# A change to a kernel

A Trainium2 kernel in raw Bass. Each change is traced through the code before it is run; then its result is given, and at the end why.

## The inputs

The reference program's inputs, by name, type and shape:

~~~text
x: float32 [3125, 256]
src: int32 [103125]
dst: int32 [103125]
edge_attr_64: float32 [103125, 64]
edge_type_6: int32 [103125]
edge_weight1: float32 [103125, 1]
node_type_3: int32 [3125]
L0_gnn_Wk: float32 [3, 256, 256]
L0_gnn_bk: float32 [3, 256]
L0_gnn_Wq: float32 [3, 256, 256]
L0_gnn_bq: float32 [3, 256]
L0_gnn_Wv: float32 [3, 256, 256]
L0_gnn_bv: float32 [3, 256]
L0_gnn_Wa: float32 [3, 256, 256]
L0_gnn_ba: float32 [3, 256]
L0_gnn_rel_pri: float32 [6, 4]
L0_gnn_rel_att: float32 [6, 4, 64, 64]
L0_gnn_rel_msg: float32 [6, 4, 64, 64]
L0_gnn_skip: float32 [3]
L0_gnn_ln_g: float32 [3, 256]
L0_gnn_ln_b: float32 [3, 256]
L1_gnn_W_node: float32 [256, 128]
L1_gnn_b_node: float32 [128]
L1_gnn_W_edge: float32 [256, 128]
L1_gnn_b_edge: float32 [128]
L1_gnn_W_mlp: float32 [128, 256]
L1_gnn_b_mlp: float32 [256]
L2_gnn_W1: float32 [320, 256]
L2_gnn_b1: float32 [256]
L2_gnn_W2: float32 [256, 256]
L2_gnn_b2: float32 [256]
L2_gnn_Wg: float32 [320, 256]
L2_gnn_bg: float32 [256]
L2_gnn_gamma: float32 [256]
L2_gnn_beta: float32 [256]
L3_gnn_W1: float32 [256, 256]
L3_gnn_a_src1: float32 [8, 32]
L3_gnn_a_dst1: float32 [8, 32]
L3_gnn_b1: float32 [256]
L3_gnn_W2: float32 [256, 256]
L3_gnn_a_src2: float32 [8, 32]
L3_gnn_a_dst2: float32 [8, 32]
L3_gnn_b2: float32 [256]
~~~

## The kernel

This version passes the check below. Parts that the changes do not touch are left out, as marked.

~~~python
from contextlib import ExitStack
# ... lines 2 to 7 stand in the diff
ALU = mybir.AluOpType
ACT = mybir.ActivationFunctionType
AX = mybir.AxisListType
P = 128
D = 256
SLOTS = 8
SUPER = P * SLOTS
TYPES = 3
RELS = 6
H0 = 4
H3 = 8
DE = 64
U = 3
HW3 = D // H3 + 1
GAT_W = D + H3
MSG_W = GAT_W + H3 + 1
RAISE = 2.0 ** 100
ACC_W = D + 8
FAR = 8192.0
BIG = 1e30
NQ = 104
OPEN = P - NQ
UT = 2
KV_W = 2 * D + 8
SUM_W = D + RELS
ROUND = 1.5 * 2.0 ** 23
START = 16
LN_EPS = 1e-5
def ds(i, n):
    return bass.ds(i, n)
# ... lines 38 to 49 left out
def gnn(nc, a, out, n_nodes, n_edges):
    NPAD = a["x"].shape[0]
    EPAD = P * a["src"].shape[1]
    NB = NPAD // P
# ... lines 54 to 61 left out
    T_LANES = 2 * UT * H0 * RELS
    top = ExitStack()
    early = ExitStack()
    def sb(ctx, name, shape, dt=F32):
        return ctx.enter_context(nc.sbuf_tensor(name, shape, dt))
    def ps(ctx, name, shape):
        return ctx.enter_context(nc.psum_tensor(name, shape, F32))
# ... lines 69 to 93 left out
        def sb(self, name, shape, dt=F32):
            return sb(self.ctx, self.tag + name, shape, dt)
        def ps(self, name, shape):
            return ps(self.ctx, self.tag + name, shape)
# ... lines 98 to 102 left out
    type_rows_table = dram("type_rows_table", [TYPES, NPAD])
# ... lines 104 to 111 left out
    rstd = sb(top, "rstd", [P, NB])
    nmr = sb(top, "nmr", [P, NB])
    ident = sb(top, "ident", [P, P])
# ... lines 115 to 118 left out
    type_mask = sb(top, "type_mask", [P, TYPES, NB])
# ... lines 120 to 127 left out
    X = sb(hidden, "x_in", [P, NB, D])
    def block_of(b):
        return ds(b, 1)
    def prepare():
        with Stage(("consts", "stats_ready", "t_ready", "red_ready", "row_ready", "lo_ready",
# ... lines 133 to 176 left out
            with nc.Block() as block:
                @block.sync
                def _(sp):
# ... lines 180 to 184 left out
                    sp.dma_start(X[:, :, :], a["x"].rearrange("(b p) d -> p b d", p=P)).then_inc(S["loads"], 16)
                    with nc.allow_non_contiguous_dma(reason="one node type per partition"):
                        sp.dma_start(nt_i[:, :], a["ntype"].rearrange("(b p) -> p b", p=P)).then_inc(S["loads"], 16)
                    sp.dma_start(nt3_i[:, :], a["ntype"].partition_broadcast(TYPES)).then_inc(S["loads"], 16)
                    sp.dma_start(row_i[:, 0, 0:1], a["dst_row"][0:1].unsqueeze(0)).then_inc(S["loads"], 16)
                    sp.dma_start(row_i[:, 1, 0:1], a["dst_row"][0:1].unsqueeze(0)).then_inc(S["loads"], 16)
# ... lines 191 to 195 left out
                    sp.dma_start(acc_table[0:NPAD, :].rearrange("(b p) d -> p b d", p=P), NODE[:, :, 0:SUM_W]).then_inc(S["stored"], 16)
                    sp.dma_start(acc_table[NPAD:NPAD + P, :], NODE[:, 0, 0:SUM_W]).then_inc(S["stored"], 16)
                    sp.dma_start(q_table[NPAD:NPAD + P, :], NODE[:, 0, 0:D]).then_inc(S["stored"], 16)
                    sp.wait_ge(S["rel_ready"], START + 1)
                    sp.dma_start(dst_rel_table[:, :], dst_rel[:, :]).then_inc(S["stored"], 16)
                    sp.wait_ge(S["pens_ready"], START + 1)
                    sp.dma_start(pen_table[0:NS, :, :], pens[:, :, :]).then_inc(S["stored"], 16)
                    sp.dma_start(pen_table[NS:NS + 2 * U, :, :], pens[0:2 * U, :, :]).then_inc(S["stored"], 16)
                    sp.wait_ge(S["types_ready"], START + 1)
                    sp.dma_start(type_rows_table[:, :], nt3_f[:, :]).then_inc(S["stored"], 16)
                    sp.wait_ge(S["begins_ready"], START + 1)
                    sp.dma_start(first_table[:, :], first[:, :]).then_inc(S["stored"], 16)
                    sp.wait_ge(S["stored"], 16 * 8)
# ... lines 209 to 226 left out
                def _(dve):
# ... lines 228 to 248 left out
                    v.tensor_reduce(least[:, 1, :], by_tile(dz[:, :]), AX.X, ALU.max).then_inc(S["stats_ready"], 1)
# ... lines 250 to 257 left out
                    v.tensor_reduce(red[:, 1:2], psA[0:NS, P:2 * P], AX.X, ALU.max).then_inc(S["red_ready"], 1)
# ... lines 259 to 267 left out
                    half = SUPER // 2
# ... lines 269 to 283 left out
                    lo, hi, lof, hif, cnt, end, one, lo_q, hi_q, spare = (row[:, n, :] for n in range(10))
# ... lines 285 to 318 left out
                    v.tensor_tensor(by_tile(dst_rel[:, SLOTS:SLOTS + NT]), by_tile(db[:, :]), over_slots(psC[:, 0:NS]),
                                    ALU.subtract).then_inc(S["rel_ready"], 1)
                    v.tensor_scalar(minus_lo[:, 0:NS], psC[:, P:P + NS], -1.0, minus_p[:, :], ALU.mult, ALU.add)
                    link(v.tensor_tensor(by_tile(typed_rel[:, :]), by_tile(db[:, :]), over_slots(psC[:, P:P + NS]), ALU.subtract))
# ... lines 323 to 329 left out
                    def over_half(side):
                        return psF[:, side * 2 * P:(side + 1) * 2 * P].rearrange("p (h s) -> p s h", h=2)[:, 0:NS, :].unsqueeze(3).to_broadcast(
# ... lines 332 to 337 left out
                    link(v.memset(by_half(tmp[:, :])[:, :, 1, :], 2.0 * RELS))
                    link(v.tensor_tensor(code[:, :], code[:, :], tmp[:, :], ALU.add))
                    for side, at in enumerate((at_head, at_tail)):
                        link(v.scalar_tensor_tensor(tmp[:, :], code[:, :], float(RELS * side), typed_rel[:, :],
                                                    ALU.add, ALU.subtract))
# ... lines 343 to 346 left out
                    for t in range(TYPES):
                        v.tensor_scalar(type_mask[:, t, :], nt_f[:, :], float(t), None, ALU.is_equal)
                    v.tensor_scalar(nt3_f[:, :], nt3_f[:, :], iota_col[0:TYPES, :], None, ALU.is_equal).then_inc(S["types_ready"], 1)
# ... lines 350 to 353 left out
                def _(pe):
                    pe.wait_ge(S["consts"], START + 3)
                    pe.wait_ge(S["stats_ready"], START + 1)
                    nc.tensor.transpose(psA[0:NS, 0:P], least[:, 0, :], ident[:, :])
                    nc.tensor.transpose(psA[0:NS, P:2 * P], least[:, 1, :], ident[:, :]).then_inc(S["t_ready"], 1)
                    pe.wait_ge(S["red_ready"], START + 1)
                    for n in range(2):
                        last = nc.tensor.matmul(psB[0:1, n * P:n * P + NS], red[:, n:n + 1], ident[0:NS, 0:NS],
# ... lines 362 to 364 left out
                    for j in range(SLOTS):
                        last = nc.tensor.transpose(psD[:, j * P:j * P + NS],
                                                   begins[:, j * P:(j + 1) * P],
                                                   ident[0:NS, 0:NS])
                    last.then_inc(S["first_cols"], 1)
                    pe.wait_ge(S["ends_ready"], START + 1)
                    for n in range(4):
                        last = nc.tensor.matmul(psF[:, n * P:n * P + NS], ends_cols[:, n // 2, n % 2, :], ident[0:NS, 0:NS],
# ... lines 373 to 375 left out
                    for n, low in enumerate((2, 7)):
# ... lines 377 to 380 left out
    def block_stats(dve, link, values, stat, mv):
        v = nc.vector
        with dve.Fori(0, NB // GROUP) as g:
            link.turn()
            for n in range(GROUP):
                last = v.bn_stats(stat[:, n, :], values[:, ds(g * GROUP + n, 1), 0:D].squeeze(1))
            link(last)
            for n in range(GROUP):
                last = v.bn_aggr(mv[:, n, :], stat[:, n, :])
            link(last)
            link(v.tensor_copy(mean_var[:, ds(g * GROUP, GROUP), :], mv[:, :, :]))
        link.turn()
    def norm_stats():
        with Stage(("var_ready", "std_ready", "link_dve")) as st:
            stat = st.sb("stat", [P, GROUP, 6])
            std = st.sb("std", [P, NB])
            mv = st.sb("mv", [P, GROUP, 2])
            S = st.sem
            with nc.Block() as block:
                @block.vector
                def _(dve):
                    v = nc.vector
                    link = Link(dve, S["link_dve"])
                    block_stats(dve, link, X, stat, mv)
                    v.tensor_scalar(std[:, :], mean_var[:, :, 1], LN_EPS, None, ALU.add).then_inc(S["var_ready"], 1)
                    dve.wait_ge(S["std_ready"], START + 1)
                    link(v.reciprocal(rstd[:, :], std[:, :]))
                    link(v.scalar_tensor_tensor(nmr[:, :], mean_var[:, :, 0], -1.0, rstd[:, :], ALU.mult, ALU.mult))
                @block.scalar
                def _(act):
                    act.wait_ge(S["var_ready"], START + 1)
# ... lines 412 to 455 stand in the diff
                                         a["rel_pri"][:, h].partition_broadcast(64)).then_inc(S["rel_in"], 16)
                    with sp.Fori(0, NB) as b:
                        sp.wait_ge(S["rel_a"], START + 2 * b + 2)
                        sp.wait_ge(S["rel_v"], START + 2 * b + 2)
                        sp.dma_start(kv_table.rearrange("(r n) d -> n r d", r=RELS)[ds(b * P, P), :, :],
                                     rows[:, :, :]).then_inc(S["k_out"], 16)
                        sp.dma_start(q_table[ds(b * P, P), :], NODE[:, block_of(b), 0:D].squeeze(1)).then_inc(S["k_out"], 16)
                        sp.wait_ge(S["k_out"], 32 * b + 32)
                        sp.sem_inc(S["stored"], 1)
# ... lines 465 to 499 stand in the diff
                    finish_block(NB - 1, False)
                @block.vector
# ... lines 502 to 539 stand in the diff
                        pe.wait_ge(S["kvT"], START + b)
                        for lo, hi in ((0, 512), (512, 3 * D)):
                            for t in range(TYPES):
                                for c in range(2):
                                    nc.tensor.matmul(psY[:, lo:hi], hT[:, 2 * t + c, :], w3[:, c, t, lo:hi],
                                                     start=(t == 0 and c == 0), stop=False)
                            pe.wait_ge(S["hot"], START + b + 1)
                            last = nc.tensor.matmul(psY[:, lo:hi], hot3[:, :], b3[:, lo:hi],
                                                    start=False, stop=True)
                        last.then_inc(S["qkv"], 1)
                        if ahead:
                            transposed(b + 1)
                        pe.wait_ge(S["kv"], START + 2 * b + 2)
                        for q in range(4):
                            last = nc.tensor.transpose(psY[:, q * P:(q + 1) * P], kv[:, q * P:(q + 1) * P], ident[:, :])
                        last.then_inc(S["kvT_ps"], 1)
                        pe.wait_ge(S["kvT"], START + b + 1)
# ... lines 557 to 565 stand in the diff
                    if NB > 1:
                        with pe.Fori(0, NB - 1) as b:
                            finish_block(b, True)
                    finish_block(NB - 1, False)
    def gather_program(pool, S, table, idx, rows, stage_idx, used, per_super):
        with pool.Fori(0, PAIRS) as i:
            for u in range(2):
                pool.wait_ge(used, START + per_super * (2 * i + u - 1))
                hold(pool, held)
                nc.gpsimd.tensor_copy(stage_idx[:, u, :], idx[:, ds((2 * i + u) * SLOTS, SLOTS)]).then_inc(S["idx_staged"], 1)
                pool.wait_ge(S["idx_staged"], START + 2 * i + u + 1)
                hold(pool, held)
                for j in range(SLOTS):
                    pool.indirect_dma_start(
                        out=rows[:, u * SLOTS + j, :], out_offset=None, in_=table,
                        in_offset=bass.IndirectOffsetOnAxis(ap=stage_idx[:, u, j:j + 1], axis=0),
                    ).then_inc(row_sems[u * SLOTS + j], 16)
    slot_landed = [top.enter_context(nc.semaphore(f"slot{n}")) for n in range(2 * U)]
    group_passes = [0]
    def slot_rows_in(eng, slot, i):
        eng.wait_ge(slot_landed[slot], 16 * SLOTS * (i + 1 + TURNS * group_passes[0]))
    row_sems = [top.enter_context(nc.semaphore(f"row{n}")) for n in range(2 * SLOTS)]
    passes = [0]
    held = top.enter_context(nc.semaphore("held"))
    def rows_in(eng, i, u, slots=range(SLOTS)):
        for j in slots:
            eng.wait_ge(row_sems[u * SLOTS + j], 16 * i + 16 + 16 * PAIRS * passes[0])
    BOUNDED = "the work table holds numbers that prepare() works out and clamps"
    def work_of(eng, row):
        _, values = nc.values_load_multi_w_load_instructions(
            work[0:1, ds(row, 1), :].squeeze(1), engines=[eng.engine], min_val=0, max_val=NS * NB,
# ... lines 597 to 602 left out
    def one_hot(out, rel, columns=None):
        return nc.vector.tensor_tensor(out, rel.unsqueeze(2).to_broadcast([P, SLOTS, P]),
                                       (iota_row[:, :] if columns is None else columns).unsqueeze(1).to_broadcast([P, SLOTS, P]), ALU.is_equal)
    def gather_groups(pool, S, table, idx, rows, stage_idx, freed, lead, read, per_group):
        nc.gpsimd.tensor_copy(stage_idx[:, 0, :], idx[:, 0:U * SLOTS]).then_inc(S["idx_staged"], 1)
        with pool.Fori(0, TURNS) as i:
            for g in range(2):
                q = 2 * i + g
                pool.wait_ge(S["idx_staged"], START + q + 1)
                for u in range(U):
# ... lines 613 to 615 left out
                    for j in range(SLOTS):
                        pool.indirect_dma_start(
                            out=rows[:, slot, j, :], out_offset=None, in_=table,
# ... lines 619 to 625 left out
    T_SLOTS = 6
# ... lines 627 to 629 left out
    def typed_pass():
        HALF = SLOTS // 2
        G = H0 * RELS
        HS = SUPER // 2
        WT = 2 * UT * H0
        BACK = WT + T_LANES
        with Stage(("idx_staged", "hotrow", "expanded", "x_hotrow", "x_expanded", "expand_read", "rows_read", "scored",
                    "to_scan_ps", "deltas", "exped", "totalled", "back_ps", "messages", "onehot", "x_onehot", "summed",
                    "x_summed", "opened", "x_opened", "ready", "link_dve", "link_act"),
                   ("dst0", "dst1", "q0", "q1", "xq", "pens_in", "acc0", "acc1", "x_acc", "open0", "open1", "ends_out")) as st:
            S = st.sem
            rows = st.sb("rows", [P, T_SLOTS, SLOTS, KV_W])
# ... lines 642 to 645 left out
            hot = st.sb("hot", [P, UT, SLOTS, P])
# ... lines 647 to 655 left out
            att = st.sb("att", [P, UT, 2, HALF, H0])
            mine = st.sb("mine", [P, UT, 2, HALF, RELS])
# ... lines 658 to 661 left out
            rel = st.sb("rel", [P, SLOTS])
# ... lines 663 to 686 left out
            with nc.Block() as block:
# ... lines 688 to 714 left out
                def _(sp):
# ... lines 716 to 736 left out
                    def store(q, u):
# ... lines 738 to 745 left out
                        sp.dma_start(open_table[ds(s, 1), :, :].squeeze(0), outs[NQ:P, u, :]).then_inc(S[f"open{u}"], 16)
# ... lines 747 to 802 left out
                def _(dve):
# ... lines 804 to 819 left out
                    def spread_types(q):
# ... lines 821 to 824 left out
                        wide = [P, HALF, H0, RELS]
# ... lines 826 to 832 left out
                    def make_hot(q, u):
# ... lines 834 to 838 left out
                        one_hot(hot[:, u, :, :], typed_rel[:, ds(s * SLOTS, SLOTS)], columns).then_inc(S["onehot"], 1)
                    def extra_hots(q, u):
# ... lines 841 to 843 left out
                        with dve.If(more):
                            link(v.tensor_copy(rel[:, :], typed_rel[:, ds(s * SLOTS, SLOTS)]))
                            with dve.Fori(x0, x1) as x:
# ... lines 847 to 850 left out
                                one_hot(xhot[:, :, :], rel[:, :]).then_inc(S["x_onehot"], 1)
# ... lines 852 to 854 left out
                    def segment_maxima(q):
# ... lines 856 to 862 left out
                        v.scalar_tensor_tensor(lanes, seg[:, :], -0.5 * BIG, lanes, ALU.max, ALU.subtract).then_inc(S["deltas"], 1)
# ... lines 864 to 872 left out
                    def edge_weights(q):
                        dve.wait_ge(S["back_ps"], START + q + 1)
                        wide = [P, HALF, H0, RELS]
# ... lines 876 to 924 left out
                def _(act):
# ... lines 926 to 937 left out
                    def make_extra_hotrows(q, u):
# ... lines 939 to 951 left out
                        nc.scalar.copy(mark[:, u:u + 1], ones_col[:, :]).then_inc(S["rows_read"], 1)
                    def take_sums(q, u):
# ... lines 954 to 959 left out
                        nc.scalar.copy(outs[:, u, :], psM[u][:, 0:SUM_W]).then_inc(S["opened"], 1)
                        with act.If(more):
                            with act.Fori(x0, x1) as x:
# ... lines 963 to 965 left out
                                nc.scalar.copy(x_outs[:, :], psM[u][:, 0:SUM_W]).then_inc(S["x_opened"], 1)
                    def exponentials(q):
# ... lines 968 to 970 left out
                        nc.scalar.activation(ex[:, :], lanes, ACT.Exp, scale=-1.0).then_inc(S["exped"], 1)
# ... lines 972 to 988 left out
                def _(pe):
# ... lines 990 to 1014 left out
                    def scatter(q, u, slot):
# ... lines 1016 to 1021 left out
                        sum_up(psM[u], hot[:, u, :, :], slot).then_inc(S["summed"], 1)
# ... lines 1023 to 1059 left out
    def typed_combine():
        G = H0 * RELS
        with Stage(("flags", "flag_rows", "coefs", "coef_cols", "comb", "hot", "summed", "added", "link_dve", "link_act",
                    "acted"), ("loads", "values", "node_in")) as st:
            S = st.sem
            SIDES = 4
# ... lines 1066 to 1075 left out
            hot = st.sb("hot", [NS, 2, SIDES, P])
# ... lines 1077 to 1079 left out
            with nc.Block() as block:
                @block.sync
                def _(sp):
                    sp.dma_start(NODE[:, :, 0:SUM_W], acc_table[0:NPAD, :].rearrange("(b p) d -> p b d", p=P)).then_inc(S["node_in"], 16)
# ... lines 1084 to 1092 left out
                    sp.dma_start(X[:, :, :], a["x"].rearrange("(b p) d -> p b d", p=P)).then_inc(S["values"], 16)
# ... lines 1094 to 1107 left out
                def _(dve):
# ... lines 1109 to 1135 left out
                    v.tensor_tensor(run[:, :], tops, run[:, :], ALU.subtract).then_inc(S["coefs"], 1)
# ... lines 1137 to 1157 left out
                    for b in range(NB):
# ... lines 1159 to 1162 left out
                        last.then_inc(S["hot"], 1)
# ... lines 1164 to 1171 left out
                def _(pe):
# ... lines 1173 to 1181 left out
                    for b in range(NB):
                        pe.wait_ge(S["hot"], START + b + 1)
# ... lines 1184 to 1192 left out
    def weighted_pass(table):
        with Stage(("idx_staged", "onehot", "x_onehot", "summed", "x_summed", "x_added", "added", "link_dve")) as st:
            S = st.sem
            rows = st.sb("rows", [P, 2 * U, SLOTS, D])
            stage_idx = st.sb("stage_idx", [P, 2, U * SLOTS], I32)
            rel = st.sb("rel", [P, SLOTS])
            hot = st.sb("hot", [P, U, SLOTS, P])
# ... lines 1200 to 1202 left out
            with nc.Block() as block:
# ... lines 1204 to 1244 left out
                def _(pe):
# ... lines 1246 to 1249 left out
                    with pe.Fori(0, TURNS) as i:
                        for n in range(2 * U):
# ... lines 1252 to 1256 left out
                            sum_up(psM[n % 2], hot[:, n % U, :, :], n).then_inc(S["summed"], 1)
# ... lines 1258 to 1262 left out
    def edge_mlp_pass():
        with Stage(("onehot", "x_onehot", "pre_ps", "pre", "gate", "rT_ps", "rT", "core", "msg", "summed", "added", "x_summed",
# ... lines 1265 to 1267 left out
            LATE = 2
            G_DEEP = SLOTS
            HALF = SLOTS // 2
            table_tile = st.sb("table_tile", [P, 1])
            rows = st.sb("rows", [P, 2 * SLOTS, 2 * D])
            stage_idx = st.sb("stage_idx", [P, 2, SLOTS], I32)
            rel = st.sb("rel", [P, SLOTS])
            hot = st.sb("hot", [P, SLOTS, P])
# ... lines 1276 to 1287 left out
            psR = [st.ps(f"psR{n}", [P, 512]) for n in range(2)]
            psC = [st.ps(f"psC{n}", [P, 512]) for n in range(2)]
            psM = st.ps("psM", [P, 512])
            with nc.Block() as block:
# ... lines 1292 to 1295 left out
                def _(sp):
                    for lo in (0, DE):
                        sp.dma_start(wb[lo:lo + DE, 0:D], a["l2_w1"][D:D + DE, :]).then_inc(S["w_in"], 16)
                        sp.dma_start(wb[lo:lo + DE, D:2 * D], a["l2_wg"][D:D + DE, :]).then_inc(S["w_in"], 16)
                    sp.dma_start(w2[:, :, :], a["l2_w2"].rearrange("(c p) d -> p c d", p=P)).then_inc(S["w_in"], 16)
                    sp.dma_start(b2[:, :], a["l2_b2"].partition_broadcast(P)).then_inc(S["w_in"], 16)
                    view = a["ea"].rearrange("(s p j) d -> p s (j d)", p=P, j=SLOTS)
                    sp.dma_start(ea[:, 0, :], view[:, 0, :]).then_inc(S["ea0"], 16)
                    with sp.Fori(0, PAIRS) as i:
                        for u in range(2):
                            s = 2 * i + u
                            sp.wait_ge(S["eaT_ps"], START + s)
                            sp.dma_start(ea[:, 1 - u, :], view[:, ds(s + 1, 1), :].squeeze(1)).then_inc(S[f"ea{1 - u}"], 16)
                    sp.wait_ge(S["ea0"], 16 * PAIRS + 16)
                @block.vector
                def _(dve):
# ... lines 1312 to 1316 left out
                    last.then_inc(S["zeroed"], 1)
                    dve.wait_ge(S["zeroed"], START + 1)
                    dve.wait_ge(S["w_in"], 96)
                    with dve.Fori(0, PAIRS) as i:
                        for u in range(2):
# ... lines 1322 to 1324 left out
                            for k in range(HALF):
# ... lines 1326 to 1336 left out
                                for y in range(2):
                                    q, half = (2 * k + y - 2 * LATE) % SLOTS, u if k >= LATE else 1 - u
# ... lines 1339 to 1343 left out
                                if k == 0:
# ... lines 1345 to 1347 left out
                                    one_hot(hot[:, :, :], rel[:, :]).then_inc(S["onehot"], 1)
                                if k == HALF - 1:
# ... lines 1350 to 1353 left out
                                    with dve.If(more):
                                        with dve.Fori(x0, x1) as x:
                                            link.turn()
                                            link(v.tensor_scalar(rel[:, :], rel[:, :], -float(P), None, ALU.add))
                                            one_hot(xhot[:, :, :], rel[:, :]).then_inc(S["x_onehot"], 1)
# ... lines 1359 to 1363 left out
                def _(act):
                    link = Link(act, S["link_act"])
                    def copy_ea(buf):
                        nc.scalar.copy(eaT[:, buf, :, :].rearrange("d t e -> d (t e)"), psEA[:, :]).then_inc(S["eaT"], 1)
                    act.wait_ge(S["zeroed"], START + 1)
                    act.wait_ge(S["eaT_ps"], START + 1)
                    copy_ea(0)
                    with act.Fori(0, PAIRS) as i:
                        link.turn()
                        link(nc.scalar.activation(table_tile[:, :], table_tile[:, :], ACT.Sigmoid))
                        for u in range(2):
                            s = 2 * i + u
                            for k in range(HALF):
# ... lines 1377 to 1383 left out
                                for y in range(2):
                                    act.wait_ge(S["rT_ps"], START + t + y + 1)
                                    act.wait_ge(S["core"], START + t + y - 1)
                                    nc.scalar.activation(rT[:, (2 * k + y - 2) % DEEP, :, :].rearrange("p c e -> p (c e)"),
                                                         psR[y][:, 0:2 * P], ACT.Relu).then_inc(S["rT"], 1)
# ... lines 1389 to 1392 left out
                def _(pe):
# ... lines 1394 to 1402 left out
                    pe.wait_ge(S["zeroed"], START + 1)
                    pe.wait_ge(S["ea0"], 16)
                    transpose_ea(0)
                    with pe.Fori(0, PAIRS) as i:
                        for u in range(2):
                            s = 2 * i + u
                            x0, x1, _, more = work_of(pe, s)
                            for k in range(HALF):
# ... lines 1411 to 1414 left out
                                for y in range(2):
                                    lo = y * DE
# ... lines 1417 to 1437 left out
                                if k == LATE:
# ... lines 1439 to 1442 left out
                                    sum_up(psM, hot, 1 - u).then_inc(S["summed"], 1)
# ... lines 1444 to 1450 left out
    def normed(act, out_tile, b, scale=None, bias=None):
        return nc.scalar.activation(out_tile, X[:, block_of(b), :].squeeze(1), ACT.Relu, bias=nmr[:, ds(b, 1)], scale=rstd[:, ds(b, 1)])
    def finish_typed():
        with Stage(("prep", "sk", "tm", "tT_ps", "tT", "trans", "h", "mixed", "var", "std", "norm_ready", "normed",
# ... lines 1455 to 1467 left out
            hot3 = st.sb("hot3", [TYPES, P])
            tT = st.sb("tT", [P, 2 * TYPES, P])
            type_rows = st.sb("type_rows", [TYPES, NPAD])
# ... lines 1471 to 1478 left out
            psT = st.ps("psT", [P, 1024])
            psY = st.ps("psY", [P, 512])
            psG = st.ps("psG", [P, 512])
            with nc.Block() as block:
                @block.sync
                def _(sp):
# ... lines 1485 to 1490 left out
                    sp.dma_start(skip[:, :], a["skip"].partition_broadcast(P)).then_inc(S["w_in"], 16)
                    sp.dma_start(type_rows[:, :], type_rows_table).then_inc(S["w_in"], 16)
                @block.scalar
                def _(act):
# ... lines 1495 to 1497 left out
                    with act.Fori(0, NB) as b:
                        for t in range(TYPES):
                            last = nc.scalar.activation(tm[:, t, :], NODE[:, block_of(b), 0:D].squeeze(1), ACT.Copy,
                                                        scale=rn3[:, t, ds(b, 1)])
                        last.then_inc(S["tm"], 1)
                        act.wait_ge(S["trans"], START + b)
                        nc.scalar.copy(hot3[:, :], type_rows[:, ds(b * P, P)]).then_inc(S["hot"], 1)
                        act.wait_ge(S["tT_ps"], START + b + 1)
                        nc.scalar.copy(tT[:, :, :].rearrange("p a c -> p (a c)"), psT[:, 0:6 * P]).then_inc(S["tT"], 1)
                        normed(act, h[:, block_of(b), :].squeeze(1), b).then_inc(S["h"], 1)
# ... lines 1508 to 1510 left out
                    with act.Fori(0, NB) as b:
                        act.wait_ge(S["affine"], START + b)
                        nc.scalar.copy(hot3[:, :], type_rows[:, ds(b * P, P)]).then_inc(S["hot"], 1)
                        nc.scalar.activation(NODE[:, block_of(b), 0:D].squeeze(1), NODE[:, block_of(b), 0:D].squeeze(1),
                                             ACT.Identity, bias=shift[:, ds(b, 1)], scale=rs[:, ds(b, 1)]).then_inc(S["normed"], 1)
                @block.vector
                def _(dve):
# ... lines 1518 to 1547 left out
                    with dve.Fori(0, NB) as b:
                        link.turn()
                        at = NODE[:, block_of(b), 0:D].squeeze(1)
                        dve.wait_ge(S["normed"], START + b + 1)
# ... lines 1552 to 1561 left out
                def _(pe):
                    pe.wait_ge(S["w_in"], 16 * 8)
                    with pe.Fori(0, NB) as b:
# ... lines 1565 to 1573 left out
                        pe.wait_ge(S["hot"], START + b + 1)
                        nc.tensor.matmul(psY[:, 0:D], hot3[:, :], ba[:, :], start=False,
                                         stop=True).then_inc(S["trans"], 1)
                    with pe.Fori(0, NB) as b:
                        pe.wait_ge(S["hot"], START + NB + b + 1)
                        pe.wait_ge(S["affine_used"], START + b)
                        nc.tensor.matmul(psG[:, :], hot3[:, :], gb[:, :], start=True, stop=True).then_inc(S["affine"], 1)
    def store_normed():
        with Stage(("h",), ("h_out",)) as st:
            S = st.sem
            h = st.sb("h", [P, NB, D])
            with nc.Block() as block:
                @block.scalar
                def _(act):
                    with act.Fori(0, NB) as b:
                        normed(act, h[:, block_of(b), :].squeeze(1), b).then_inc(S["h"], 1)
                @block.sync
                def _(sp):
                    with sp.Fori(0, NB) as b:
                        sp.wait_ge(S["h"], START + b + 1)
                        sp.dma_start(h_table[ds(b * P, P), :], h[:, block_of(b), :].squeeze(1)).then_inc(S["h_out"], 16)
                    sp.wait_ge(S["h_out"], 16 * NB)
    def finish_weighted():
        with Stage(("h", "hT_ps", "hT", "hid_ps", "hid", "y", "done"), ("w_in",)) as st:
# ... lines 1598 to 1603 left out
            hT = st.sb("hT", [P, 4, P])
            hid = st.sb("hid", [P, P])
            upd = st.sb("upd", [P, D])
            psT = st.ps("psT", [P, 512])
            psH = st.ps("psH", [P, P])
            psY = st.ps("psY", [P, D])
            with nc.Block() as block:
                @block.sync
                def _(sp):
# ... lines 1613 to 1615 left out
                    sp.dma_start(bm[:, :], a["l1_bm"].partition_broadcast(P)).then_inc(S["w_in"], 16)
                    sp.dma_start(bh[:, 0:1], a["l1_bn"].unsqueeze(1)).then_inc(S["w_in"], 16)
# ... lines 1618 to 1654 left out
    def edge_mlp_table():
        with Stage(("h", "hT_ps", "hT", "y", "rows"), ("w_in", "r_out")) as st:
            S = st.sem
            w = st.sb("w", [P, 2, 2 * D])
            bias = st.sb("bias", [P, 2 * D])
            h = st.sb("h", [P, D])
            hT = st.sb("hT", [P, 2, P])
            r = st.sb("r", [P, NB, 2 * D])
            psT = st.ps("psT", [P, 2 * P])
# ... lines 1664 to 1703 left out
    def finish_edge_mlp():
        with Stage(("h", "var", "std", "norm_ready", "normed", "link_dve"), ("w_in",)) as st:
# ... lines 1706 to 1715 left out
            wide = [P, NB, D]
# ... lines 1717 to 1750 left out
    def gat_tables(layer, dst_alpha, elu_source):
        with Stage(("h", "low", "low_exp", "elu", "hT_ps", "hT", "y", "rows", "alphas", "link_dve"), ("w_in", "r_out")) as st:
# ... lines 1753 to 1756 left out
            hT = st.sb("hT", [P, 2, P])
# ... lines 1758 to 1760 left out
            wide = r[:, :, 0:D].rearrange("p b (h c) -> p b h c", h=H3)
            psT = st.ps("psT", [P, 2 * P])
# ... lines 1763 to 1804 left out
                        v.tensor_copy(r[:, block_of(b), 0:D].squeeze(1), psY[:, :]).then_inc(S["rows"], 1)
# ... lines 1806 to 1828 left out
    def gat_pass(layer, dst_alpha):
        with Stage(("idx_staged", "scored", "hotrow", "expanded", "x_hotrow", "x_expanded", "to_scan_ps",
# ... lines 1831 to 1835 left out
            rows = st.sb("rows", [P, 2 * U, SLOTS, GAT_W])
# ... lines 1837 to 1840 left out
            hot = st.sb("hot", [P, U, SLOTS, P])
# ... lines 1842 to 1847 left out
            rel = st.sb("rel", [P, SLOTS])
# ... lines 1849 to 1865 left out
            with nc.Block() as block:
# ... lines 1867 to 1902 left out
                def _(dve):
# ... lines 1904 to 1924 left out
                    def add_scaled(sums, b, count):
                        at = NODE[:, ds(b, 1), :].squeeze(1).rearrange("p (h c) -> p h c", h=H3)
                        wide = [P, H3, HW3]
# ... lines 1928 to 2165 left out
    def gat_normalise(layer, last_layer):
        with Stage(("link_dve", "done"), ("w_in", "stored")) as st:
# ... lines 2168 to 2172 left out
            bias = bb[:, :].rearrange("p (h c) -> p h c", h=H3).unsqueeze(1).to_broadcast([P, NB, H3, HW3 - 1])
# ... lines 2174 to 2196 left out
    with top:
# ... lines 2198 to 2203 left out
        X = sb(top, "x_nodes", [P, NB, D])
# ... lines 2205 to 2240 left out
_BEHIND = {"src": SUPER, "dst": SUPER, "dst_row": SUPER, "etype": SUPER, "etype_row": SUPER, "weight": SUPER, "ea": SUPER}
_BY_TILE = ("src", "dst", "etype", "weight")
def kernel(**inputs):
# ... lines 2244 to 2248 left out
    def give(key, array):
        name = f"in_{key}"
        arrays[name] = array
        args[key] = nc.dram_tensor(name, array.shape, mybir.dt.from_np(array.dtype), kind="ExternalInput").ap()
    for key, name in _NAMES.items():
        give(key, np.ascontiguousarray(inputs[name]))
    for key, (name, unit) in _PADDED.items():
# ... lines 2256 to 2258 left out
        rows = -(-(array.shape[0] + _BEHIND.get(key, 0)) // unit) * unit + {"ea": SUPER, "dst_row": (2 * U + 1) * SUPER}.get(key, 0)
# ... lines 2260 to 2271 left out
~~~

## The check

Each version is built for the chip and then run in the instruction-level simulator with its race detector on. The run must end, and the outputs must be finite and agree with the reference within bounds. A version can fail by a data race, a semaphore race, a deadlock, NaN or inf, wrong values, a read of memory that it has not written, or a refusal by the build. The simulator fills memory that was never written with NaN and refuses most reads of bytes that still belong to an earlier tile.

## Change 1, to the kernel above

~~~diff
--- before.py
+++ after.py
@@ -2,6 +2,7 @@
 import concourse.bass as bass
 from concourse import mybir
 F32 = mybir.dt.float32
+F32R = mybir.dt.float32r
 BF16 = mybir.dt.bfloat16
 I32 = mybir.dt.int32
 U16 = mybir.dt.uint16
@@ -412,44 +413,55 @@
                     nc.scalar.activation(std[:, :], std[:, :], ACT.Sqrt).then_inc(S["std_ready"], 1)
     def typed_tables():
         with Stage(("masks", "hm", "hT_ps", "hT", "qkv", "kv", "kvT_ps", "kvT", "rel", "rel_a", "rel_v",
-                    "weights_ready", "hot", "stored", "link_dve", "zeroed"), ("w_in", "types_in", "rel_in", "k_out")) as st:
+                    "weights_ready", "hot", "stored", "link_dve", "zeroed", "b_ready"), ("w_in", "types_in", "b_in", "rel_in", "k_out")) as st:
             S = st.sem
             w3 = st.sb("w3", [P, 2, TYPES, 3 * D])
-            b3 = st.sb("b3", [TYPES, 3 * D])
-            rel = st.sb("rel", [P, 2, 2, RELS, P])
+            LOW = 32
+            BIAS = LOW + TYPES
+            b3 = st.sb("b3", [BIAS, 3 * D], F32R)
+            b_in = st.sb("b_in", [BIAS, 3 * D])
+            DK = D // H0
+            rel = st.sb("rel", [P, 2, 2, RELS, DK])
             pri = st.sb("pri", [P, 2, RELS])
-            rs3 = st.sb("rs3", [P, TYPES, NB])
-            nm3 = st.sb("nm3", [P, TYPES, NB])
-            hm = st.sb("hm", [P, TYPES, D])
-            hot3 = st.sb("hot3", [TYPES, P])
+            h = st.sb("h", [P, D])
+            hot3 = st.sb("hot3", [BIAS, P], F32R)
+            mask_rows = st.sb("mask_rows", [P, TYPES, NPAD])
             hT = st.sb("hT", [P, TYPES * 2, P])
             kv = st.sb("kv", [P, 2 * D])
             kvT = st.sb("kvT", [P, 4, P])
             rows = st.sb("rows_out", [P, RELS, KV_W])
-            type_rows = st.sb("type_rows", [TYPES, NPAD])
-            psT = st.ps("psT", [P, 1024])
+            type_rows = st.sb("type_rows", [BIAS, NPAD])
+            psT = st.ps("psT", [P, 2 * P])
             psY = st.ps("psY", [P, 1024])
             psR = [st.ps(f"psR{n}", [P, 1024]) for n in range(2)]
-            N_W = 9 * 2 + 3
+            N_W = 9 * 2
+            def head_rows(n, c):
+                return rows[:, :, n * D + c * P:n * D + (c + 1) * P].rearrange("p r (y d) -> p y r d", y=2)
+            def head_sums_of(c):
+                return psR[c][:, :].rearrange("p (y x) -> p y x", y=2)[:, :, 0:RELS * DK].rearrange("p y (r d) -> p y r d", r=RELS)
             with nc.Block() as block:
                 @block.gpsimd
                 def _(pool):
-                    nc.gpsimd.memset(rel[:, :, :, :, :], 0.0).then_inc(S["zeroed"], 1)
+                    nc.gpsimd.memset(b_in[:, :], 0.0)
+                    nc.gpsimd.memset(type_rows[:, :], 0.0).then_inc(S["zeroed"], 1)
                 @block.sync
                 def _(sp):
-                    sp.dma_start(type_rows[:, :], type_rows_table).then_inc(S["types_in"], 16)
+                    for t in range(TYPES):
+                        sp.dma_start(mask_rows[:, t, :], type_rows_table[t, :].partition_broadcast(P)).then_inc(S["types_in"], 16)
                     for n, w in enumerate(("wq", "wk", "wv")):
                         for t in range(TYPES):
                             for c in range(2):
                                 sp.dma_start(w3[:, c, t, n * D:(n + 1) * D],
                                              a[w][t, c * P:(c + 1) * P, :]).then_inc(S["w_in"], 16)
-                    for n, w in enumerate(("bq", "bk", "bv")):
-                        sp.dma_start(b3[:, n * D:(n + 1) * D], a[w]).then_inc(S["w_in"], 16)
                     sp.wait_ge(S["zeroed"], START + 1)
+                    for lo in (0, LOW):
+                        sp.dma_start(type_rows[lo:lo + TYPES, :], type_rows_table).then_inc(S["b_in"], 16)
+                        for n, w in enumerate(("bq", "bk", "bv")):
+                            sp.dma_start(b_in[lo:lo + TYPES, n * D:(n + 1) * D], a[w]).then_inc(S["b_in"], 16)
                     for h in range(H0):
                         half = slice((h % 2) * 64, (h % 2) * 64 + 64)
                         for n, w in enumerate(("rel_att", "rel_msg")):
-                            sp.dma_start(rel[half, n, h // 2, :, half],
+                            sp.dma_start(rel[half, n, h // 2, :, :],
                                          a[w][:, h, :, :].rearrange("r d e -> d r e")).then_inc(S["rel_in"], 16)
                         with nc.allow_non_contiguous_dma(reason="six priorities of a head"):
                             sp.dma_start(pri[half, h // 2, :],
@@ -465,35 +477,25 @@
                     sp.wait_ge(S["k_out"], 32 * NB)
                 @block.scalar
                 def _(act):
-                    act.wait_ge(S["masks"], START + 1)
-                    def masked(b):
-                        for t in range(TYPES):
-                            last = nc.scalar.activation(hm[:, t, :], X[:, block_of(b), :].squeeze(1), ACT.Relu,
-                                                        bias=nm3[:, t, ds(b, 1)], scale=rs3[:, t, ds(b, 1)])
-                        last.then_inc(S["hm"], 1)
+                    def normalised(b):
+                        act.wait_ge(S["hT_ps"], START + b)
+                        normed(act, h[:, :], b).then_inc(S["hm"], 1)
                     def types(b):
                         nc.scalar.copy(hot3[:, :], type_rows[:, ds(b * P, P)]).then_inc(S["hot"], 1)
-                    def masked_transposed(b):
-                        act.wait_ge(S["hT_ps"], START + b + 1)
-                        nc.scalar.copy(hT[:, :, :].rearrange("p a c -> p (a c)"), psT[:, 0:6 * P]).then_inc(S["hT"], 1)
                     def finish_block(b, ahead):
                         if ahead:
-                            masked(b + 1)
+                            normalised(b + 1)
                             act.wait_ge(S["qkv"], START + b + 1)
                             types(b + 1)
                         act.wait_ge(S["kvT_ps"], START + b + 1)
                         nc.scalar.copy(kvT[:, :, :].rearrange("p a c -> p (a c)"), psY[:, 0:4 * P]).then_inc(S["kvT"], 1)
-                        if ahead:
-                            masked_transposed(b + 1)
                         act.wait_ge(S["stored"], START + b)
                         for n in range(2):
                             act.wait_ge(S["rel"], START + 4 * b + 2 * n + 1)
-                            nc.scalar.copy(rows[:, :, n * D:n * D + P], psR[0][:, 0:RELS * P].rearrange(
-                                "p (r d) -> p r d", r=RELS)).then_inc(S["rel_a"], 1)
-                    masked(0)
-                    act.wait_ge(S["types_in"], 16)
+                            nc.scalar.copy(head_rows(n, 0), head_sums_of(0)).then_inc(S["rel_a"], 1)
+                    normalised(0)
+                    act.wait_ge(S["b_in"], 16 * 8)
                     types(0)
-                    masked_transposed(0)
                     if NB > 1:
                         with act.Fori(0, NB - 1) as b:
                             finish_block(b, True)
@@ -502,38 +504,50 @@
                 def _(dve):
                     v = nc.vector
                     link = Link(dve, S["link_dve"])
+                    def mask_turned(b):
+                        dve.wait_ge(S["hT_ps"], START + b + 1)
+                        wide = [P, TYPES, 2, P]
+                        v.tensor_tensor(hT[:, :, :].rearrange("p (t c) n -> p t c n", t=TYPES),
+                                        psT[:, :].rearrange("p (c n) -> p c n", c=2).unsqueeze(1).to_broadcast(wide),
+                                        mask_rows[:, :, ds(b * P, P)].unsqueeze(2).to_broadcast(wide), ALU.mult).then_inc(S["hT"], 1)
                     link(v.memset(rows[:, :, 2 * D:KV_W], 0.0))
                     for r in range(RELS):
                         v.memset(rows[:, r, 2 * D + r:2 * D + r + 1], 1.0)
-                    for t in range(TYPES):
-                        link(v.tensor_tensor(rs3[:, t, :], rstd[:, :], type_mask[:, t, :], ALU.mult))
-                        last = v.tensor_tensor(nm3[:, t, :], nmr[:, :], type_mask[:, t, :], ALU.mult)
-                        if t < TYPES - 1:
-                            link(last)
-                    last.then_inc(S["masks"], 1)
+                    dve.wait_ge(S["b_in"], 16 * 8)
+                    link(v.tensor_copy(b3[:, :], b_in[:, :]))
+                    v.tensor_tensor(b3[LOW:BIAS, :], b_in[LOW:BIAS, :], b3[LOW:BIAS, :].bitcast(F32), ALU.subtract).then_inc(S["b_ready"], 1)
+                    dve.wait_ge(S["types_in"], 16 * TYPES)
+                    mask_turned(0)
                     dve.wait_ge(S["rel_in"], 16 * 3 * H0)
                     link(v.tensor_scalar(pri[:, :, :], pri[:, :, :], 0.125, None, ALU.mult))
                     for c in range(2):
                         last = v.tensor_tensor(rel[:, 0, c, :, :], rel[:, 0, c, :, :],
-                                               pri[:, c, :].unsqueeze(2).to_broadcast([P, RELS, P]), ALU.mult)
+                                               pri[:, c, :].unsqueeze(2).to_broadcast([P, RELS, DK]), ALU.mult)
                         last.then_inc(S["weights_ready"], 1)
-                    with dve.Fori(0, NB) as b:
+                    def finish_block(b, ahead):
                         dve.wait_ge(S["qkv"], START + b + 1)
                         v.tensor_copy(kv[:, :], psY[:, D:3 * D]).then_inc(S["kv"], 1)
                         v.tensor_copy(NODE[:, block_of(b), 0:D].squeeze(1), psY[:, 0:D]).then_inc(S["kv"], 1)
+                        if ahead:
+                            mask_turned(b + 1)
                         dve.wait_ge(S["stored"], START + b)
                         for n in range(2):
                             dve.wait_ge(S["rel"], START + 4 * b + 2 * n + 2)
-                            v.tensor_copy(rows[:, :, n * D + P:(n + 1) * D], psR[1][:, 0:RELS * P].rearrange(
-                                "p (r d) -> p r d", r=RELS)).then_inc(S["rel_v"], 1)
+                            v.tensor_copy(head_rows(n, 1), head_sums_of(1)).then_inc(S["rel_v"], 1)
+                    if NB > 1:
+                        with dve.Fori(0, NB - 1) as b:
+                            finish_block(b, True)
+                    finish_block(NB - 1, False)
                 @block.tensor
                 def _(pe):
                     pe.wait_ge(S["w_in"], 16 * N_W)
                     pe.wait_ge(S["weights_ready"], START + 2)
+                    pe.wait_ge(S["b_ready"], START + 1)
                     def transposed(b):
                         pe.wait_ge(S["hm"], START + b + 1)
-                        for q in range(2 * TYPES):
-                            last = nc.tensor.transpose(psT[:, q * P:(q + 1) * P], hm[:, q // 2, (q % 2) * P:(q % 2 + 1) * P], ident[:, :])
+                        pe.wait_ge(S["hT"], START + b)
+                        for c in range(2):
+                            last = nc.tensor.transpose(psT[:, c * P:(c + 1) * P], h[:, c * P:(c + 1) * P], ident[:, :])
                         last.then_inc(S["hT_ps"], 1)
                     def finish_block(b, ahead):
                         pe.wait_ge(S["hT"], START + b + 1)
@@ -557,9 +571,10 @@
                         for n in range(2):
                             for c in range(2):
                                 pe.wait_ge(S["rel_v" if c else "rel_a"], START + 2 * b + n)
-                                for lo, hi in ((0, 4), (4, RELS)):
-                                    last = nc.tensor.matmul(psR[c][:, lo * P:hi * P], kvT[:, 2 * n + c, :],
-                                                            rel[:, n, c, lo:hi, :].rearrange("p r d -> p (r d)"),
+                                for y in range(2):
+                                    half = slice(y * DK, (y + 1) * DK)
+                                    last = nc.tensor.matmul(psR[c][:, y * 512:y * 512 + RELS * DK], kvT[half, 2 * n + c, :],
+                                                            rel[half, n, c, :, :].rearrange("p r d -> p (r d)"),
                                                             start=True, stop=True)
                                 last.then_inc(S["rel"], 1)
                     transposed(0)
~~~

### Trace

1. Diff, hunk by hunk.
 - Adds the dtype name `F32R`.
 - Stage: new semaphores `b_ready` (compute) and `b_in` (DMA).
 - Buffers: `b3` and `hot3` become 35-row F32R. New `b_in` is [35, 768]. `rel` shrinks from 128 to 64 inner columns. `rs3`, `nm3` and `hm` give way to `h` [P, 256] and `mask_rows` [P, 3, NPAD]. `type_rows` gets 35 rows, `psT` goes from 1024 to 256 columns, and `N_W` from 21 to 18.
 - Pool: two memsets, of `b_in` and `type_rows`, replace the memset of `rel`.
 - SP: three mask broadcasts; bias and type loads at partitions 0 and 32; `rel` loads without the column half.
 - ACT: `normalised` replaces `masked`, `masked_transposed` goes, and the copies out of `psR` are reshaped.
 - DVE: `mask_turned`, the split of `b3` into high and low parts, and a peeled last block.
 - PE: a wait on `b_ready`, two transposes instead of six, and 64-row relation matmuls.

2. Bias load. Does every row of `b_in` and `type_rows` have a writer? The Pool memsets cover all 35 rows, and `zeroed` is raised by the second. GpSimd is strict FIFO, and each core takes its share of the second memset after the first, so its completion covers both. SP runs `sp.wait_ge(S["zeroed"], START + 1)` before writing rows 0-2 and 32-34. Each `lo` issues 1 + 3 DMAs, 8 in all, and ACT and DVE both wait for `16 * 8`. This closes.

3. Bias split. `link(v.tensor_copy(b3[:, :], b_in[:, :]))` rounds all 35 rows. The next line writes rows 32-34 as `b_in` minus the rounded value. Both SBUF inputs start at partition 32, so they share a quadrant. Rows 3-31 are zero in both `b3` and `hot3`. The product over 35 rows is therefore high part plus low part for the node's type. Output widths 512 and 256 each stay in one bank of `psY`, if `psY` starts on a bank; placement of the 1 KiB `psT` ahead of it is decided by an allocator that is not printed. The values close.

4. Relation matmuls. Is each byte of `rel` that is read also written? For h = 0..3, `rel[half, n, h // 2, :, :]` fills 64 partitions × 6 × 64; two halves, two c and two n cover all of it. The old zeroing was needed only for the off-diagonal blocks, which no longer exist. `kvT[half, ...]` and `rel[half, ...]` start at the same partition, 0 or 64. Outputs go to columns 0..383 and 512..895, so the two row tiles write different banks, if `psR[c]` starts on a bank. That matters because the Trainium skill's PSUM page makes it an error when different row tiles of one tiling mode write one bank × quadrant at the same time. `head_sums_of(c)` reads [P, 2, 6, 64], and `head_rows(n, c)` writes column n·256 + c·128 + y·64 + d, which is the old layout. This closes.

5. DMA counts. `w_in` has 3 × 3 × 2 = 18 increments against `N_W = 9 * 2`. `types_in` has 3 against `16 * TYPES`. `rel_in` has 4 × (2 + 1) = 12 against `16 * 3 * H0`. All agree.

6. Steady state, middle block b = 1.
 - ACT inside `finish_block(0, True)` calls `normalised(1)`: it waits `hT_ps` START+1, so the transposes of block 0 have read `h`, and raises `hm` to START+2.
 - PE `transposed(1)` waits `hm` START+2 and `hT` START+1, so `psT` has been read.
 - DVE `finish_block(0, True)` has passed `qkv` START+1, so the matmuls have finished with `hT`. It raises `kv` twice and then runs `mask_turned(1)`, which waits `hT_ps` START+2.
 - PE reaches its `kv` wait after `transposed(1)`, and DVE raised `kv` before `mask_turned(1)`. No cycle exists here.
 - In the last block `ahead` is False on all three engines, so counts end matched at NB.

7. Start-up is different from the steady state, so it is run by hand. DVE order in the new code:
 - `link(v.memset(...))` and the ones in `rows`;
 - `dve.wait_ge(S["b_in"], 16 * 8)`, the two bias operations, `b_ready` to START+1;
 - `dve.wait_ge(S["types_in"], 16 * TYPES)`;
 - `mask_turned(0)`, whose first line is `dve.wait_ge(S["hT_ps"], START + b + 1)`, that is START+1;
 - only then `dve.wait_ge(S["rel_in"], 16 * 3 * H0)`, the `pri` scaling, and the two `last.then_inc(S["weights_ready"], 1)`.

8. Who raises `hT_ps`? The only increment is `last.then_inc(S["hT_ps"], 1)` in PE's `transposed`. The PE program begins with `pe.wait_ge(S["w_in"], 16 * N_W)`, `pe.wait_ge(S["weights_ready"], START + 2)` and `pe.wait_ge(S["b_ready"], START + 1)`. The first call, `transposed(0)`, stands below these and after the function definitions.

9. Can `weights_ready` reach START+2 another way? Its only increments are the two on DVE after `mask_turned(0)`. Both sit behind DVE's wait for `hT_ps`. PE waits for `weights_ready` before `transposed(0)`; DVE waits for `transposed(0)` before raising `weights_ready`. Could the starting value help? The waits throughout count up from START: `zeroed` START+1 after one increment, `weights_ready` START+2 after two, `hT_ps` START for the free first trip of `normalised(0)`. START+1 on `hT_ps` therefore needs one real increment. DVE executes its stream in order, so the scaling cannot pass the wait.

10. Was this ordering safe before the change? Earlier, ACT did the copy from `psT`, and DVE reached `weights_ready` after raising `masks` with no wait on PE. The PE wait at the top was harmless then. Moving that copy to DVE, ahead of the relation scaling, closes the loop.

11. State when stopped: DVE at `hT_ps` START+1, PE at `weights_ready` START+2, ACT after `types(0)` at the `kvT_ps` wait (or at `qkv` if NB > 1), and SP at `rel_a`. None of ACT and SP can raise either of the two semaphores.

12. Remaining places. `mask_rows` adds 12·NPAD bytes per partition. The value of NPAD and some of the other live tensors are not printed, so no total can be formed; `typed_pass` alone places about 99,840 bytes of `rows`, so a refusal for space looks unlikely. The dimensions of `mask_turned` are [P, 3, 2, 128] on all three operands, with one input in PSUM and one in SBUF, which VectorE may take.

13. Weighing. The DVE/PE cycle at the first block follows from printed lines and is met on every schedule, whatever NB is. A build refusal over the F32R operands or PSUM placement is only possible, with no line that shows it. The forecast is a deadlock in `typed_tables`, between `mask_turned(0)` and the PE wait on `weights_ready`.

Verdict before the run: it deadlocks (chance of passing: 3 in 100).

### Result

The version deadlocked.

~~~text
DeadlockException: Deadlock detected!
simulate(): machine quiescent with 9 timeline(s) still parked — deadlock:
  Core 0: PE waits for DVE, DVE waits for PE.
  The program has branches, so an instruction said to be still to come may never run.
  Core 0: PE is stuck at I-752 (EventSemaphore, just before kernel.py:550): st3_weights_ready (Sem163) is 16 and must be >= 18. DVE I-694 (TensorTensor, kernel.py:524) would add 1, but comes 2 instructions after I-690, where DVE is stuck; 1 more instruction would add to it.
  Core 0: DVE is stuck at I-690 (TensorTensor, kernel.py:510): st3_hT_ps (Sem154) is 16 and must be >= 17. PE I-755 (Matmult, kernel.py:550) would add 1, but comes 3 instructions after I-752, where PE is stuck; 1 more instruction would add to it.
  Core 0: PL is stuck at I-867 (EventSemaphore, just before kernel.py:88): barrier_Pool_Activation_PE_DVE_SP_gather (Sem96) is 0 and must be >= 4. ACT I-858 (Drain, just after kernel.py:495) would add 1, but comes 18 instructions after I-20772, where ACT is stuck; 147 more instructions would add to it.
  Core 0: ACT is stuck at I-20772 (FusedRegOps, just before kernel.py:1467): st3_hT_ps (Sem154) is 16 and must be >= 17. PE I-755 (Matmult, kernel.py:550) would add 1, but comes 3 instructions after I-752, where PE is stuck; 1 more i
~~~

## Trying a fix

Steps 7 to 9 found it: PE's `weights_ready` is 16 of 18, DVE's `hT_ps` 16 of 17. ACT's line, cut short, also wants `hT_ps` 17, in `normalised(1)`, correcting step 11. DVE must scale `rel` before `mask_turned(0)`; moving that call leaves PE's guard intact.

~~~diff
--- before.py
+++ after.py
@@ -518,5 +518,4 @@
                     v.tensor_tensor(b3[LOW:BIAS, :], b_in[LOW:BIAS, :], b3[LOW:BIAS, :].bitcast(F32), ALU.subtract).then_inc(S["b_ready"], 1)
                     dve.wait_ge(S["types_in"], 16 * TYPES)
-                    mask_turned(0)
                     dve.wait_ge(S["rel_in"], 16 * 3 * H0)
                     link(v.tensor_scalar(pri[:, :, :], pri[:, :, :], 0.125, None, ALU.mult))
@@ -525,4 +524,5 @@
                                                pri[:, c, :].unsqueeze(2).to_broadcast([P, RELS, DK]), ALU.mult)
                         last.then_inc(S["weights_ready"], 1)
+                    mask_turned(0)
                     def finish_block(b, ahead):
                         dve.wait_ge(S["qkv"], START + b + 1)
~~~

DVE reaches both `weights_ready` increments after waits that only SP and Pool feed, so PE passes 18, runs `transposed(0)` and raises `hT_ps` to 17 for DVE and ACT. No count or buffer changes. Later blocks already hand `psT`, `hT` and `h` over in a matched order. The remaining risk is a fault not yet reached: the F32R bias product, the 64-row relation matmuls or a numerical bound. None shows in the printed lines. Chance of passing: 88 in 100.

The patched version passed the check.

The run confirms the cause, and with PE's wait left where it is, the order added is no more than needed. The patched version was not run on a chip. The patch gives up no overlap that could have run, since PE's `transposed(0)` already waited for `weights_ready`. "DVE must scale `rel`" first is too strong: `transposed(0)` above PE's wait would also do. "only SP and Pool feed" omits the waits of `link`, whose semaphore `link_dve` is by its name and use DVE's own; the class `Link` is not printed.

## Why change 1 failed

An engine's stream cannot pass its own wait, so two engines stop for good when each one's increment lies behind its wait on the other. The rule comes from the code and the message. Before the change, ACT's `masked_transposed(0)` waited for the transposes, and DVE scaled `rel` without waiting for PE. A chip would hang as well (not run): the Trainium skill's page on debugging hangs lists unsatisfiable semaphore waits as a cause.

The trace in hindsight. The forecast of the trace was right, and steps 7 to 9 decided it.

Step 11 is false on ACT: "after `types(0)` at the `kvT_ps` wait (or at `qkv` if NB > 1)". The call `normalised(1)`, the first in `finish_block(0, True)`, stands before the `qkv` wait and needs `hT_ps` at START+1. Step 6 had read that wait correctly. Step 9's "The waits throughout count up from START" is too wide: waits on DMA semaphores, such as `16 * N_W`, count from zero. The two semaphores of the cycle do count from START.

The doubts of steps 12 and 13 about the build are settled: the version was built and simulated, so neither space, nor the F32R operands, nor PSUM placement led to a refusal. The bank placement in steps 3 and 4 rests on an allocator that is not printed. The patched version keeps those operands and passed, which settles nothing about the chip. No second fault showed.

To carry over. When a wait on another engine is moved into an engine's start-up code, list every increment that now lies behind it and check whether the awaited engine waits for one of them, directly or through another engine, before it raises the awaited semaphore. Do this for the first block separately from the steady loop.
